# Two attention layers with quantised context, nearest-neighbour lookup and routed low-rank experts

A Trainium2 kernel in raw Bass, and a series of changes to it. Each change is traced through the code, then its result is given.

Each engine runs its own instruction stream inside one `nc.Block()`, and only named semaphores order one stream against another. The tensor engine writes the eight banks of `banks` with projections, transposes, scores and the distances of 16 point tiles, and `hold_clock` adds idle matmuls whose results are never used. The scalar engine quantises context chunks and copies banks to SBUF, signalling counters such as `prep_evac`, `PT_ready` and `rows_l1`. The vector engine searches each distance tile for its 16 nearest points and raises `dist_free` when a tile's buffer may be rewritten. GpSimd computes inverse deviations in `power` and the `hi_mask` flags by which `pick` selects gathered rows.

## The inputs

The reference program's inputs, by name, type and shape:

~~~text
x: float32 [2, 64, 1024]
ctx_4096: float32 [2, 1024, 1024]
L0_xattn_x1_scale: float32 [1]
L0_xattn_x1_zp: float32 [1]
L0_xattn_x2_scale: float32 [1]
L0_xattn_x2_zp: float32 [1]
L0_attn_wq: float32 [1024, 1024]
L0_attn_bq: float32 [1024]
L0_attn_wk: float32 [1024, 256]
L0_attn_bk: float32 [256]
L0_attn_wv: float32 [1024, 256]
L0_attn_bv: float32 [256]
L0_ffn_A: float32 [64, 16, 1024]
L0_ffn_B: float32 [64, 1024, 16]
L0_ffn_Wr: float32 [64, 1024]
L1_xattn_affine_w: float32 [16]
L1_xattn_affine_b: float32 [1]
L1_attn_Wq: float32 [1024, 1024]
L1_attn_Wk: float32 [1024, 256]
L1_attn_Wv: float32 [1024, 256]
L1_attn_Wo: float32 [1024, 1024]
L1_ffn_route_w: float32 [8, 1024]
L1_ffn_A: float32 [8, 16, 1024]
L1_ffn_Bw: float32 [8, 1024, 16]
~~~

## The kernel

This version passes the check below. Parts that the changes do not touch are left out, as marked.

~~~python
from contextlib import ExitStack
import numpy as np
import concourse.bass as bass
from concourse import mybir
F32 = mybir.dt.float32
BF16 = mybir.dt.bfloat16
U32 = mybir.dt.uint32
ALU = mybir.AluOpType
ACT = mybir.ActivationFunctionType
AX = mybir.AxisListType
P = 128
NB = 2
S = 64
D = 1024
KT = D // P
HALF = 512
H, KV, DH = 32, 8, 32
DKV = KV * DH
NPTS = 1024
NN = 16
TILES = NB * NPTS // P
KROWS = 24
FEAT = 56
LO, HI = 128, 8
EXPERTS, RANK = 64, 16
EXP1 = 8
SCALING0 = 2.0
QMAX = 255.0
QMID = 128.0
EPS = 1e-5
ATTN_SCALE = float(1.0 / np.sqrt(np.float32(DH)))
LOWEST = -3.0e38
U8 = mybir.dt.uint8
PAIRS = TILES // 2
PICKS = ((0, 2), (2, 4), (4, 5), (5, 6), (6, 7), (7, 8))
GROUPS = ((0, 8), (8, 12), (12, 14), (14, 16))
LOW_BANK = (7, 4, 5, 3)
NORM_BANK = (4, 2, 2, 2, 2)
MASKED = -1.0e30
NORM_OF = (0, 1, 2, 4, 5)
CHUNKS = tuple((i // 4, 2 * (i % 4), 2) for i in range(7)) + ((1, 6, 1), (1, 7, 1))
C_ID, C_COS, C_SIN, C_MASK, C_IOTA, C_PCOL, C_SELJ, C_SELK = 0, 128, 160, 192, 256, 264, 265, 273
C_ALL = 289
def shape_constants():
# ... lines 45 to 50 left out
    c[:, C_COS:C_COS + DH] = np.tile(np.cos(ang), (1, 2))
    c[:, C_SIN:C_SIN + DH] = np.concatenate([-np.sin(ang), np.sin(ang)], axis=1)
    c[:, C_MASK:C_MASK + S] = np.where(np.arange(S)[None, :] <= pos[:, None], 0.0, MASKED)
    c[:, C_IOTA:C_IOTA + HI] = np.arange(HI)
    c[:, C_PCOL] = np.arange(P)
    f = np.arange(P) % S
# ... lines 57 to 59 left out
    c[:, C_SELK:C_SELK + NN] = (f // 4)[:, None] == np.arange(NN)[None, :]
    return c
def build(nc, A, out):
    with ExitStack() as ctx:
        sems = {}
        def sem(name):
            if name not in sems:
                sems[name] = ctx.enter_context(nc.semaphore(name))
            return sems[name]
        def sb(name, shape, dt=F32):
            return ctx.enter_context(nc.sbuf_tensor(name, shape, dt))
# ... lines 71 to 80 left out
        vsb = sb("vsb", [P, NB, DKV])
        hi_mask = sb("hi_mask", [P, TILES * NN, HI], U8)
        knn_d = sb("knn_d", [P, NPTS])
        knn_rows = sb("knn_rows", [P, KT * (EXP1 + P)])
# ... lines 85 to 99 left out
        hif = sb("hif", [P, TILES * NN])
        loT = sb("loT", [P, len(GROUPS), P], BF16)
        rt = sb("rt", [P, 6 * EXPERTS])
        tbl = bufZ[:, 0:192].rearrange("p (t c) -> p t c", t=3)
# ... lines 104 to 109 left out
        xout = bufX[:, 0:D]
        ident = cst[:, C_ID:C_ID + P]
        cosb = cst[:, C_COS:C_COS + DH]
        sinb = cst[:, C_SIN:C_SIN + DH]
        maskb = cst[:, C_MASK:C_MASK + S]
        iota8 = cst[:, C_IOTA:C_IOTA + HI]
        pcol = cst[:, C_PCOL:C_PCOL + 1]
        idle_pat = cst[:, C_ID:C_ID + P].bitcast(BF16)
        s1, z1, s2, z2 = (scal[:, i:i + 1] for i in range(4))
        r1, r2, d1, d2, ss = (sc2[:, i:i + 1] for i in range(5))
        banks = ctx.enter_context(nc.psum_tensor("banks", [P, 4 * NPTS], F32))
        pair = [banks[:, NPTS * i:NPTS * (i + 1)] for i in range(4)]
        def expert_out(h, i):
            return bank[i + h][:, :].rearrange("p (q i) -> p i q", i=8)
        def dist_buf(t):
            return pair[1 if t in (1, 3, 14) else 0]
        bank = [pair[i // 2][:, (i % 2) * HALF:(i % 2 + 1) * HALF] for i in range(8)]
        c2 = arc[:, :].bitcast(BF16).rearrange("p (b k n) -> p b k n", b=NB, k=KT)
        BT = arc[:, :].rearrange("p (c n) -> p c n", c=KT)
        Wo = arc[:, :].rearrange("p (k n) -> p k n", k=KT)
        AT = ard[:, :].rearrange("p (k n) -> p k n", k=KT)
        Wq1 = ard[:, :].rearrange("p (k n) -> p k n", k=KT)
        W0 = are[:, :].rearrange("p (k n) -> p k n", k=KT)
        Wkv1 = are[:, 8192:12288].rearrange("p (k n) -> p k n", k=KT)
        LOb = [are[:, 0:8192].bitcast(BF16), ring[:, :].bitcast(BF16)]
        a1raw = bufX[:, 0:D]
        b1raw = bufX[:, D:2 * D].rearrange("p (k i r) -> p k i r", k=EXP1, i=8)
        rwraw = bufY[0:EXP1, D:2 * D]
        wrraw = ard[0:EXPERTS, 0:1024]
        slot = [ring[:, 2048 * i:2048 * i + 2048] for i in range(4)]
        quant = bufZ[:, 0:1024].bitcast(U8).rearrange("p (i n) -> p i n", i=2)
        quant_x = bufZ[:, 1024:1280].bitcast(U8)
        def ctx_chunk(i):
            b, k, n = CHUNKS[i]
            return (ard if b else ring)[:, k * D:(k + n) * D]
        bias = bufY[0:1, 0:1536]
        c1T = xnT[:, :].bitcast(BF16).rearrange("p (k b m) -> p k b m", k=KT, b=NB)
# ... lines 147 to 149 left out
        PT = bufX[:, :].rearrange("p (r c m) -> p r c m", r=4, c=4)
        PT_AT = (0, 3, 1, 2)
        def half_of(u):
            return pair[u % 2][:, :].rearrange("p (r m) -> p r m", r=2)[:, :, 256 * (u // 2):256 * (u // 2) + 256]
        BT1 = bperm[:, :]
        permuted = [(are if u < 4 else ring)[:, 1024 * (u % 4):1024 * (u % 4) + 1024] for u in range(8)] + [bperm[:, :]]
        knn_L, knn_R = ([knn_rows[32 * b:32 * b + KROWS, HALF * i:HALF * (i + 1)].bitcast(BF16) for b in range(NB)]
                        for i in range(2))
# ... lines 158 to 162 left out
        FEAT_PAIR = (3, 2)
        w1T = knn_rows[:, 0:KT * (EXP1 + P)].rearrange("p (k n) -> p k n", k=KT)
        def layer_weights(l):
            if l == 0:
                return (lambda k, h: W0[:, k, h * HALF:(h + 1) * HALF], lambda k: W0[:, k, D:D + DKV],
                        lambda k: W0[:, k, D + DKV:D + 2 * DKV])
            return (lambda k, h: Wq1[:, k, h * HALF:(h + 1) * HALF], lambda k: Wkv1[:, k, 0:DKV],
                    lambda k: Wkv1[:, k, DKV:2 * DKV])
        ctx_v = A["ctx_4096"].rearrange("b (k p) n -> b p k n", p=P)
        out_v = out.rearrange("b s d -> (b s) d")
        lo_scratch = nc.dram_tensor("lo_scratch", (NB, P, P), BF16, kind="Internal").ap()
        block = ctx.enter_context(nc.Block())
        @block.sync
        def _(sp):
            def load(dst, src, name):
                sp.dma_start(dst, src).then_inc(sem(name), 16)
            for b in range(NB):
                load(pts[:, 0:2, b * 8:b * 8 + 8], A["ctx_4096"][b, 0:2, :].rearrange("c (p i) -> p c i", p=P), "ld_xy")
            def load_ctx(i):
                b, k, n = CHUNKS[i]
                load(ctx_chunk(i).rearrange("p (k n) -> p k n", k=n), ctx_v[b, :, k:k + n, :], f"ld_ctx{i}")
            sp.wait_ge(sem("ld_cst"), 16)
            for i in range(len(CHUNKS)):
                load_ctx(i)
            for n, (o, w) in (("L0_attn_bq", (0, D)), ("L0_attn_bk", (D, DKV)), ("L0_attn_bv", (D + DKV, DKV))):
# ... lines 188 to 208 left out
            def low_rows(i):
                t0, t1 = GROUPS[i]
                b, r = t0 // 8, slice((t0 % 8) * NN, (t0 % 8) * NN + (t1 - t0) * NN)
                sp.wait_ge(sem("loT_ready"), i + 1)
# ... lines 213 to 221 left out
            load(Wq1, A["L1_attn_Wq"].rearrange("(k p) n -> p k n", p=P), "ld_wq")
            for i in range(1, len(GROUPS)):
                low_rows(i)
            sp.wait_ge(sem("picked"), 5)
            load(Wo, A["L1_attn_Wo"].rearrange("(k p) n -> p k n", p=P), "ld_wo")
            for h in range(2):
                sp.wait_ge(sem("out_ready"), h + 1)
                sp.dma_start(out_v[:, h * HALF:(h + 1) * HALF], xout[:, h * HALF:(h + 1) * HALF]).then_inc(sem("stored"), 16)
            sp.wait_ge(sem("stored"), 32)
        @block.tensor
        def _(pe):
            mm, tp = nc.tensor.matmul, nc.tensor.transpose
            def dist(t):
                b, u, n4 = t // 8, (t // 4) % 2, t % 4
                if t % 8 == 0:
                    pe.wait_ge(sem(f"rows_l{b}"), 1)
                    pe.wait_ge(sem(f"rows_r{b}"), 1)
                if t == 14:
                    pe.wait_ge(sem("prep_evac"), 32)
                elif t >= 5:
                    pe.wait_ge(sem("dist_free"), 14 if t == 15 else t)
                elif t >= 2:
                    pe.wait_ge(sem("dist_free"), t - 1)
                q = knn_L[b].rearrange("r (u i n) -> r u n i", u=2, n=4)[:, u, n4, :]
                for h in range(2):
                    m = mm(dist_buf(t)[:, h * HALF:(h + 1) * HALF], q, knn_R[b][:, h * HALF:(h + 1) * HALF],
                           start=True, stop=True)
                m.then_inc(sem("dist_ready"), 1)
            def hold_clock(n, bk, low=0):
                for _ in range(n):
                    mm(bank[bk][low:P, 0:2 * P], idle_pat[:, low:P], idle_pat[:, :], start=True, stop=True)
            def transpose_points(b):
                for i in range(8):
                    m = tp(pair[FEAT_PAIR[b]][0:FEAT, i * P:(i + 1) * P], feat[:, 8 * b + i, :], ident)
                m.then_inc(sem(f"points{b}_filled"), 1)
            def transpose_x(n):
                for h in range(2):
                    pe.wait_ge(sem("xn_ready"), 2 * NORM_OF[n] + h + 1)
                    for k in range(4 * h, 4 * h + 4):
                        m = tp(bank[NORM_BANK[n] + h][:, (k % 4) * P:(k % 4 + 1) * P], xn[:, k * P:(k + 1) * P], ident)
                    m.then_inc(sem("xnT_filled"), 1)
            def prep(g, bk):
                s, j = (g // 4) % 4, g % 4
                if g >= 16:
                    pe.wait_ge(sem("perm_ready"), (g - 16) // 2 + 1)
                elif j == 0:
                    pe.wait_ge(sem(f"ld_a{s}"), 16)
                for q in range(4):
                    if g < 16:
                        k, c = 2 * j + q // 2, q % 2
                        src = slot[s][:, c * D + k * P:c * D + (k + 1) * P]
                    else:
                        o = (g % 2) * HALF + q * P
                        src = permuted[(g - 16) // 2][:, o:o + P]
                    m = tp(bank[bk][:, q * P:(q + 1) * P], src, ident)
                m.then_inc(sem("prep_filled"), 1)
            def preps(first, n, banks, at=()):
                for i in range(n):
                    if i in at:
                        dist(at[i])
                    if i >= len(banks):
                        pe.wait_ge(sem("prep_evac"), first + i - len(banks) + 1)
                    prep(first + i, banks[i % len(banks)])
            def transpose_q(l):
                pe.wait_ge(sem("rope_done"), 3 * l + 2)
                for h in range(2):
                    for c in range(4):
                        m = tp(bank[2 + h][:, c * P:(c + 1) * P], bufX[:, (4 * h + c) * P:(4 * h + c + 1) * P], ident)
                    m.then_inc(sem("qT_filled"), 1)
            def transpose_k(l):
                pe.wait_ge(sem("rope_done"), 3 * l + 3)
                for a in range(2):
                    m = tp(bank[6][:, a * P:(a + 1) * P], bufX[:, D + a * P:D + (a + 1) * P], ident)
                m.then_inc(sem("kT_filled"), 1)
            qkv_out = [bank[4], bank[5], bank[6][:, 0:DKV], bank[7][:, 0:DKV]]
            def add_bias(g):
                k0, n = ((0, HALF), (HALF, HALF), (D, DKV), (D + DKV, DKV))[g]
                mm(qkv_out[g], onesr[:, :], bias[:, k0:k0 + n], start=True, stop=False)
# ... lines 300 to 311 left out
            def transpose_low(i):
                t0, t1 = GROUPS[i]
                pe.wait_ge(sem("lo_ready"), i + 1)
                tp(bank[LOW_BANK[i]][0:(t1 - t0) * NN, 0:P], lof[:, t0 * NN:t1 * NN], ident).then_inc(sem("loT_filled"), 1)
            def second_attention():
                wq, wk, wv = layer_weights(1)
                def project(o, w, ks, filled):
                    for k in ks:
                        m = mm(o, xnTk[:, k, :], w(k), start=(k == 0), stop=(k == KT - 1))
                    if ks[-1] == KT - 1:
                        m.then_inc(sem(filled), 1)
                def queries_transposed(a):
                    pe.wait_ge(sem("rope_done"), 5 + a)
                    for c in range(4):
                        m = tp(bank[4 + a][:, c * P:(c + 1) * P], bufX[:, (4 * a + c) * P:(4 * a + c + 1) * P], ident)
                    m.then_inc(sem("qT_filled"), 1)
                def scores(u):
                    a, rp = u // 2, u % 2
                    pe.wait_ge(sem("qkT_ready"), 5 + a)
                    for r2 in range(2):
                        r = 2 * rp + r2
                        for j in range(4):
                            for b in range(NB):
                                m = mm(bank[r][S * b:S * b + S, (4 * a + j) * S:(4 * a + j + 1) * S],
                                       qT[32 * r:32 * r + 32, 4 * a + j, S * b:S * b + S],
                                       kTt[32 * r:32 * r + 32, a, S * b:S * b + S], start=True, stop=True)
                    m.then_inc(sem("scores_filled"), 1)
                def probs_transposed(u):
                    pe.wait_ge(sem("probs_ready"), 4 + u + 1)
                    for c in range(4):
                        o = 256 * (u // 2) + c % 2 * P
                        m = tp(bank[2 * (u % 2) + c // 2][:, o:o + P], bufY[:, u * HALF + c * P:u * HALF + (c + 1) * P], ident)
                    m.then_inc(sem("PT_filled"), 1)
# ... lines 345 to 359 left out
                def heads_transposed(a):
                    pe.wait_ge(sem("heads_ready"), a + 1)
                    for c in range(4):
                        m = tp(bank[0 if a else 4][:, c * P:(c + 1) * P], xn[:, (4 * a + c) * P:(4 * a + c + 1) * P], ident)
                    m.then_inc(sem("oT_filled"), 1)
                def out_projection(h, cs):
                    for c in cs:
                        m = mm(bank[4 + h][:, :], xnTk[:, c, :], Wo[:, c, h * HALF:(h + 1) * HALF], start=(c == 0), stop=(c == KT - 1))
                    if cs[-1] == KT - 1:
                        m.then_inc(sem("wo_filled"), 1)
# ... lines 370 to 404 left out
                pe.wait_ge(sem("oT_ready"), 2)
                for h in range(2):
                    out_projection(h, range(4, KT))
            def attention(l, at, prep_a, prep_b):
                qkv(l, at)
                if prep_a:
                    pe.wait_ge(sem("ld_wr"), 16)
                    pe.wait_ge(sem("qk_copied"), 2)
                    for k in range(KT):
                        m = tp(bank[4][:, k * EXPERTS:(k + 1) * EXPERTS], wrraw[:, k * P:(k + 1) * P],
                               ident[0:EXPERTS, 0:EXPERTS])
                    m.then_inc(sem("wrT_filled"), 1)
                    preps(*prep_a, {7: 9})
                    pe.wait_ge(sem("prep_evac"), prep_a[0] + prep_a[1])
                if l == 0:
                    transpose_q(l)
                    transpose_k(l)
                pe.wait_ge(sem("qkT_ready"), 3 * (l + 1))
                def scores(r):
                    for a in range(2):
                        for j in range(4):
                            for b in range(NB):
                                m = mm(bank[2 + r][S * b:S * b + S, (4 * a + j) * S:(4 * a + j + 1) * S],
                                       qT[32 * r:32 * r + 32, 4 * a + j, S * b:S * b + S],
                                       kTt[32 * r:32 * r + 32, a, S * b:S * b + S], start=True, stop=True)
                    m.then_inc(sem("scores_filled"), 1)
                def probs_transposed(r):
                    pe.wait_ge(sem("probs_ready"), 4 * l + r + 1)
                    for c in range(4):
                        m = tp(bank[2 + r][:, c * P:(c + 1) * P], bufY[:, r * HALF + c * P:r * HALF + (c + 1) * P], ident)
                    m.then_inc(sem("PT_filled"), 1)
                for r in range(4):
                    scores(r)
                    hold_clock(3, 6)
                dist(10)
                hold_clock(3, 6)
                pe.wait_ge(sem("v_ready"), 4)
                preps(*prep_b)
                probs_transposed(0)
                pe.wait_ge(sem("prep_evac"), prep_b[0] + prep_b[1])
                pe.wait_ge(sem("v_ready"), 4 * (l + 1))
                for r in range(4):
                    if r < 3:
                        probs_transposed(r + 1)
                    pe.wait_ge(sem("PT_ready"), 4 * l + r + 1)
                    for c in range(4):
                        g = 4 * (c // 2) + r
                        o = (2 * g + c % 2) * DH
                        for dup in range(2):
                            for b in range(NB):
                                m = mm(bank[(2 if r // 2 else 6) + dup][S * b:S * b + S, o:o + DH],
                                       PT[S * dup:S * dup + S, r, c, S * b:S * b + S],
                                       vsb[S * dup:S * dup + S, b, g * DH:(g + 1) * DH], start=True, stop=True)
                    if r % 2:
                        m.then_inc(sem("attn_filled"), 1)
            pe.wait_ge(sem("ones_set"), 1)
            pe.wait_ge(sem("ld_scal"), 64)
            mm(bank[4][:, 0:4], onesr[:, :], scale_row, start=True, stop=True).then_inc(sem("scal_spread"), 1)
            pe.wait_ge(sem("ld_cst"), 16)
            pe.wait_ge(sem("feat_ones"), 3)
# ... lines 465 to 475 left out
                for k in range(KT):
                    m = mm(bank[7][:, b:b + 1], c1T[:, k, b, :], c1T[:, k, 1 - b, S * b:S * b + 1], start=(k == 0), stop=(k == KT - 1))
            m.then_inc(sem("xsum_filled"), 1)
            for i, (b, k0, n) in enumerate(CHUNKS):
                if k0 == 0 and b == 1:
                    pe.wait_ge(sem("xsum_read"), NB)
                pe.wait_ge(sem("c2_ready"), i + 1)
                for k in range(k0, k0 + n):
                    for h in range(2):
                        m = mm(bank[4 + 2 * b + h][:, :], c1T[:, k, b, :], c2[:, b, k, h * HALF:(h + 1) * HALF],
                               start=(k == 0), stop=(k == KT - 1))
                if k == KT - 1:
                    m.then_inc(sem("xattn0_filled"), 1)
                if i == 3:
                    dist(3)
            pe.wait_ge(sem("sum0_free"), 1)
            transpose_points(1)
            dist(4)
            pe.wait_ge(sem("dist_free"), 4)
            hold_clock(10, 2)
            pe.wait_ge(sem("ld_bias"), 48)
            pe.wait_ge(sem("rows_l1"), 1)
            pe.wait_ge(sem("rows_r1"), 1)
            add_bias(0)
            add_bias(1)
            hold_clock(10, 2)
            pe.wait_ge(sem("stats_ready"), 2)
            add_bias(2)
            add_bias(3)
            hold_clock(9, 2)
            transpose_x(1)
            pe.wait_ge(sem("xnT_ready"), 6)
            attention(0, {(0, 4): 5, (1, 3): 6, (2, 2): 7, (3, 6): 8}, (0, 8, (2, 3, 5)), (8, 2, (6, 7)))
            preps(10, 6, (4, 5))
            transpose_x(2)
            pe.wait_ge(sem("xnT_ready"), 8)
            pe.wait_ge(sem("prep_evac"), 16)
            for k in range(KT):
                m = mm(bank[6][:, 0:EXPERTS], xnTk[:, k, :], wrT[:, k, :], start=(k == 0), stop=(k == KT - 1))
# ... lines 515 to 547 left out
            pe.wait_ge(sem("loT_ready"), 2)
            hold_clock(24, 4)
            pe.wait_ge(sem("xn_ready"), 8)
            pe.wait_ge(sem("wsel_ready"), 1)
            for hi in range(HI):
                m = mm(bank[6][:, 8 * hi:8 * hi + 8], xn[:, hi * LO:(hi + 1) * LO], wsel[:, 24:32], start=True, stop=True)
            m.then_inc(sem("table_filled"), 1)
# ... lines 555 to 557 left out
            R = bufY[:, 0:D].rearrange("p (u m j) -> p u j m", u=2, j=4)
            def rows_transposed(u):
                pe.wait_ge(sem("picked"), len(PICKS) if u else 4)
                for j in range(4):
                    m = tp(bank[4 + u][:, j * P:(j + 1) * P], R[:, u, j, :], ident)
                m.then_inc(sem("mixed_filled"), 1)
            for p in range(PAIRS):
                b = p // 4
                if p == 2:
                    pe.wait_ge(sem("dist_free"), TILES)
                elif p == 3:
                    pe.wait_ge(sem("loT_ready"), 4)
                pe.wait_ge(sem(f"onehot_set{p}"), 1)
                if p >= 4:
                    pe.wait_ge(sem("picked"), 1 if p < 6 else 2)
                for g in (2 * p, 2 * p + 1):
                    if g == 15:
                        rows_transposed(0)
                    for kk in range(NN):
                        blk = (g % 8) * NN + kk
                        for part in range(3):
                            m = mm(bank[(g + 4) % 8][:, kk * 32:(kk + 1) * 32], LOb[b][:, blk * P:(blk + 1) * P],
                                   tpart[:, part, 32 * b:32 * b + 32], start=(part == 0), stop=(part == 2))
                m.then_inc(sem("gather_filled"), 1)
            hold_clock(10, 6)
            rows_transposed(1)
            pe.wait_ge(sem("ld_f1"), 48)
            for h in range(2):
                for k in range(4):
                    m = tp(bank[2 + h][:, k * P:(k + 1) * P], a1raw[:, (4 * h + k) * P:(4 * h + k + 1) * P], ident)
                m.then_inc(sem("f1_filled"), 1)
            pe.wait_ge(sem("perm_ready"), 9)
            for h in range(2):
                for i in range(4):
                    m = tp(bank[6 + h][:, i * P:(i + 1) * P], permuted[8][:, (4 * h + i) * P:(4 * h + i + 1) * P], ident)
                m.then_inc(sem("f1_filled"), 1)
            for k in range(KT):
                m = tp(bank[0][:, k * EXP1:(k + 1) * EXP1], rwraw[:, k * P:(k + 1) * P], ident[0:EXP1, 0:EXP1])
            m.then_inc(sem("f1_filled"), 1)
            hold_clock(8, 1)
            pe.wait_ge(sem("f1_evac"), 2)
            transpose_x(3)
            pe.wait_ge(sem("f1_evac"), 5)
            pe.wait_ge(sem("xnT_ready"), 10)
            second_attention()
            hold_clock(26, 2)
            transpose_x(4)
            pe.wait_ge(sem("xnT_ready"), 12)
            for k in range(KT):
                m = mm(bank[6][:, 0:EXP1 + P], xnTk[:, k, :], w1T[:, k, :], start=(k == 0), stop=(k == KT - 1))
            m.then_inc(sem("h1_filled"), 1)
            hold_clock(12, 2)
            pe.wait_ge(sem("wh_ready"), 1)
            tp(bank[7][:, 0:P], xn[:, 0:P], ident).then_inc(sem("whT_filled"), 1)
# ... lines 612 to 616 left out
        def _(act):
            cp = nc.scalar.copy
            def scale_ctx(i):
                act.wait_ge(sem(f"ld_ctx{i}"), 16)
                if i >= 2:
                    act.wait_ge(sem("c2_ready"), i - 1)
                nc.scalar.activation(quant[:, i % 2, 0:CHUNKS[i][2] * D], ctx_chunk(i), ACT.Relu, bias=z2, scale=r2)\
                    .then_inc(sem("ctx_quant"), 1)
            def permute(u):
                if u < 8:
# ... lines 627 to 630 left out
                    src = slot[u // 2][:, 1024 * (u % 2):1024 * (u % 2) + 1024].rearrange("p (k i r) -> p i k r", k=8, i=8)
                else:
                    src = b1raw.rearrange("p k i r -> p i k r")
                cp(permuted[u].rearrange("p (i k r) -> p i k r", i=8, k=8), src).then_inc(sem("perm_ready"), 1)
            def evac_preps(first, n, banks):
                for i in range(n):
                    g, bk = first + i, banks[i % len(banks)]
                    act.wait_ge(sem("prep_filled"), g + 1)
                    s, j = (g // 4) % 4, g % 4
                    if g < 16:
                        dst = AT[:, 2 * j:2 * j + 2, 256 * s:256 * s + 256]
                        src = bank[bk][:, :].rearrange("p (k n) -> p k n", k=2)
                    else:
                        dst = BT[:, 2 * s + j // 2, (j % 2) * HALF:(j % 2 + 1) * HALF]
                        src = bank[bk][:, :]
                    cp(dst, src).then_inc(sem("prep_evac"), 1)
            def attention(l, prep_a, prep_b):
                if prep_a:
# ... lines 649 to 651 left out
                def evac_v():
                    act.wait_ge(sem("qkv_done"), l + 1)
                    for b in range(NB):
                        for dup in range(2):
                            cp(vsb[S * dup:S * dup + S, b, :], bank[7][S * b:S * b + S, 0:DKV]).then_inc(sem("v_ready"), 1)
# ... lines 657 to 662 left out
                def exponentials(r):
                    act.wait_ge(sem("scores_shifted"), 4 * l + r + 1)
                    p = bufY[:, r * HALF:(r + 1) * HALF]
                    nc.scalar.activation(p, p, ACT.Exp, scale=ATTN_SCALE).then_inc(sem("probs_ready"), 1)
                def evac_probs(r):
                    act.wait_ge(sem("PT_filled"), 4 * l + r + 1)
                    cp(bufX[:, r * HALF:(r + 1) * HALF], bank[2 + r][:, :]).then_inc(sem("PT_ready"), 1)
# ... lines 670 to 678 left out
            def load(dst, src, name):
                act.dma_start(dst, src).then_inc(sem(name), 16)
# ... lines 681 to 684 left out
            def evac_points(b, i):
                act.wait_ge(sem(f"points{b}_filled"), 1)
                cp((knn_R if i else knn_L)[b].rearrange("r (p i) -> r p i", i=8),
                   pair[FEAT_PAIR[b]][32 * i:32 * i + KROWS, :].rearrange("r (i p) -> r p i", i=8))\
                    .then_inc(sem(f"rows_{'lr'[i]}{b}"), 1)
            act.wait_ge(sem("parts_ready"), 1)
# ... lines 691 to 702 left out
                act.wait_ge(sem("xnT_filled"), h + 1)
                for b in range(NB):
                    src = bank[NORM_BANK[0] + h][:, :].rearrange("p (k m) -> p k m", k=4)[:, :, S * b:S * b + S]
                    cp(c1T[:, 4 * h:4 * h + 4, b, S * b:S * b + S], src).then_inc(sem("xnT_ready"), 1)
            for i in range(3, 6):
                scale_ctx(i)
            def column_sums(b):
                act.wait_ge(sem("xattn0_filled"), b + 1)
                o, s = S * b, S * (1 - b)
                for h in range(2):
                    nc.scalar.activation(bufX[o:o + S, h * HALF:(h + 1) * HALF], bank[4 + 2 * b + h][s:s + S, :],
                                         ACT.Copy, scale=sc2[s:s + S, 2:3]).then_inc(sem("colsum_ready"), 1)
            column_sums(0)
            for i in range(6, len(CHUNKS)):
                scale_ctx(i)
            column_sums(1)
            evac_points(1, 0)
            evac_points(1, 1)
            def evac_stage(n):
                for h in range(2):
                    act.wait_ge(sem("xnT_filled"), 2 * n + h + 1)
                    cp(xnT[:, h * HALF:(h + 1) * HALF], bank[NORM_BANK[n] + h][:, :]).then_inc(sem("xnT_ready"), 1)
            evac_stage(1)
            for i, (o, n) in enumerate(((0, HALF), (HALF, HALF), (0, DKV))):
                act.wait_ge(sem("k_filled") if i == 2 else sem("q_filled"), 1 if i == 2 else i + 1)
                if i == 2:
                    act.wait_ge(sem("rope_done"), 1)
                cp(xn[:, o:o + n], bank[4 + i][:, 0:n]).then_inc(sem("qk_copied"), 1)
            attention(0, (0, 8, (2, 3, 5)), (8, 2, (6, 7)))
            evac_preps(10, 6, (4, 5))
            evac_stage(2)
            def evac_low(i):
                n = (GROUPS[i][1] - GROUPS[i][0]) * NN
                act.wait_ge(sem("loT_filled"), i + 1)
                cp(loT[0:n, i, :], bank[LOW_BANK[i]][0:n, 0:P]).then_inc(sem("loT_ready"), 1)
# ... lines 738 to 748 left out
            def onehot(n, q):
                act.wait_ge(sem(f"row_done{q}"), 16)
                a = LOb[q // 4][:, 4096 * (q % 4):4096 * (q % 4) + 4096]
                nc.scalar.activation(a, a, ACT.Square, bias=pcol, scale=-1.0).then_inc(sem("squared"), 1)
                act.wait_ge(sem("squared"), n + 1)
                nc.scalar.activation(a, a, ACT.Relu, bias=1.0, scale=-1.0).then_inc(sem(f"onehot_set{q}"), 1)
# ... lines 755 to 772 left out
            def queries(a):
                act.wait_ge(sem("qT_filled"), 3 + a)
                cp(bufZ[:, a * HALF:(a + 1) * HALF], bank[4 + a][:, :]).then_inc(sem("qkT_ready"), 1)
            def exponentials(u):
                act.wait_ge(sem("scores_shifted"), 4 + u + 1)
                p = bufY[:, u * HALF:(u + 1) * HALF]
                nc.scalar.activation(p, p, ACT.Exp, scale=ATTN_SCALE).then_inc(sem("probs_ready"), 1)
            def evac_probs(u):
                act.wait_ge(sem("PT_filled"), 4 + u + 1)
                cp(bufX[:, PT_AT[u] * HALF:(PT_AT[u] + 1) * HALF].rearrange("p (r m) -> p r m", r=2),
                   half_of(u)).then_inc(sem("PT_ready"), 1)
            def evac_heads(a):
                act.wait_ge(sem("oT_filled"), a + 1)
                cp(xnT[:, a * HALF:(a + 1) * HALF], bank[0 if a else 4][:, :]).then_inc(sem("oT_ready"), 1)
            act.wait_ge(sem("kT_filled"), 2)
            cp(bufZ[:, D:D + 2 * P], bank[6][:, 256:512]).then_inc(sem("qkT_ready"), 1)
# ... lines 789 to 810 left out
        def _(dve):
            v = nc.vector
            chain = [0]
            def link(ins):
                chain[0] += 1
                ins.then_inc(sem("dve_chain"), 1)
                dve.wait_ge(sem("dve_chain"), chain[0])
            def statistics(h, view=None):
                return v.bn_stats(stats[:, h, :], x[:, h * HALF:(h + 1) * HALF] if view is None else view)
            def centre(n, parts=2):
                v.bn_aggr(mv[:, :], stats[:, 0:parts, :]).then_inc(sem("stats_ready"), 1)
                dve.wait_ge(sem("stats_ready"), n + 1)
                for h in range(2):
                    c = slice(h * HALF, (h + 1) * HALF)
                    v.tensor_scalar(xn[:, c], x[:, c], mv[:, 0:1], None, ALU.subtract).then_inc(sem("xn_ready"), 1)
            def normalise(n, meanwhile=None, parts=2):
# ... lines 827 to 830 left out
                for h in range(2):
                    c = slice(h * HALF, (h + 1) * HALF)
                    ins = v.tensor_scalar(xn[:, c], x[:, c], mv[:, 0:1], rstd[:, 0:1], ALU.subtract, ALU.mult)
                    ins.then_inc(sem("xn_ready" if n else "xn_normal"), 1)
                return ins
            def first_max(t):
                dve.wait_ge(sem("dist_ready"), t + 1)
                v.max(v8[:, 0, :], dist_buf(t)).then_inc(sem("max_done"), 1)
            def first_index(t):
                dve.wait_ge(sem("max_done"), 2 * t + 1)
                v.max_index(idx[:, t, 0:8], v8[:, 0, :], dist_buf(t))
            def take_out(t):
                if t:
                    dve.wait_ge(sem("tile_done"), t)
                v.match_replace(knn_d[:, :], v8[:, 0, :], dist_buf(t), LOWEST).then_inc(sem("dist_free"), 1)
            def second_max(t):
                dve.wait_ge(sem("dist_free"), t + 1)
                v.max(v8[:, 1, :], knn_d[:, :]).then_inc(sem("max_done"), 1)
            def second_index(t):
                dve.wait_ge(sem("max_done"), 2 * t + 2)
                v.max_index(idx[:, t, 8:16], v8[:, 1, :], knn_d[:, :]).then_inc(sem("tile_done"), 1)
            def advance(t):
                second_max(t)
                first_max(t + 1)
                second_index(t)
                first_index(t + 1)
                take_out(t + 1)
            def index_parts(i):
                t0, t1 = GROUPS[i]
                c = slice(t0 * NN, t1 * NN)
                ib = idx[:, t0:t1, :].rearrange("p t k -> p (t k)")
                dve.wait_ge(sem("tile_done"), t1)
                v.tensor_scalar(lo_part[:, c], ib, LO - 1, None, ALU.bitwise_and)
                link(v.tensor_scalar(hi_part[:, c], ib, 7, None, ALU.logical_shift_right))
                v.tensor_copy(lof[:, c], lo_part[:, c]).then_inc(sem("lo_ready"), 1)
            def onehot(q):
                b, c = q // 4, q % 4
                dve.wait_ge(sem(f"row_done{q}"), 16)
                a = LOb[b][:, 4096 * c:4096 * c + 4096]
                v.tensor_scalar(a, a, pcol, None, ALU.is_equal).then_inc(sem(f"onehot_set{q}"), 1)
# ... lines 871 to 876 left out
                def table(t, w):
                    return t.unsqueeze(1).unsqueeze(1).to_broadcast([P, nr, g, w])
# ... lines 879 to 950 left out
            def left_rows():
                dve.wait_ge(sem("points0_filled"), 1)
                v.tensor_copy(knn_L[0].rearrange("r (p i) -> r p i", i=8),
                              pair[FEAT_PAIR[0]][0:KROWS, :].rearrange("r (i p) -> r p i", i=8)).then_inc(sem("rows_l0"), 1)
            normalise(0, left_rows)
            def sums():
# ... lines 957 to 976 left out
            for b in range(NB):
# ... lines 978 to 998 left out
                if b == 0:
                    ins.then_inc(sem("sum0_free"), 1)
            link(ins)
            normalise(1, lambda: second_max(3))
# ... lines 1003 to 1014 left out
            centre(2, parts=4)
            second_index(9)
            first_index(10)
            take_out(10)
# ... lines 1019 to 1027 left out
            link(v.tensor_tensor(sel, s2_, s, ALU.not_equal))
            index_parts(0)
            dve.wait_ge(sem("route_exp"), 1)
            link(v.tensor_tensor(G, ex, sel, ALU.mult))
            link(v.tensor_reduce(sc2[:, 9:10], G, AX.X, ALU.add))
            link(v.reciprocal(sc2[:, 10:11], sc2[:, 9:10]))
            link(v.tensor_scalar(sc2[:, 11:12], sc2[:, 10:11], SCALING0, rstd[:, 0:1], ALU.mult, ALU.mult))
            second_max(10)
            first_max(11)
            def gated(h):
                dve.wait_ge(sem("h0_filled"), h + 1)
                if h == 0:
                    dve.wait_ge(sem("xnT_ready"), 8)
                v.tensor_tensor(xn[:, h * HALF:(h + 1) * HALF].rearrange("p (e r) -> p e r", r=RANK),
                                bank[4 + h][:, :].rearrange("p (e r) -> p e r", r=RANK),
                                G[:, 32 * h:32 * h + 32].unsqueeze(2).to_broadcast([P, 32, RANK]), ALU.mult)\
                    .then_inc(sem("hg_ready"), 1)
            gated(0)
            second_index(10)
            first_index(11)
            take_out(11)
            second_max(11)
            first_max(12)
            gated(1)
            second_index(11)
            first_index(12)
            take_out(12)
            second_max(12)
            index_parts(1)
            def mixed_experts(h):
                dve.wait_ge(sem("ffn0_filled"), h + 1)
                xv = x[:, h * HALF:(h + 1) * HALF]
                link(v.scalar_tensor_tensor(out=xv, in0=bank[6 + h][:, :], scalar=sc2[:, 11:12], in1=xv, op0=ALU.mult, op1=ALU.add))
                return statistics(h)
            first_max(13)
            second_index(12)
            first_index(13)
            take_out(13)
            second_max(13)
            first_max(14)
            second_index(13)
            index_parts(2)
            first_index(14)
            take_out(14)
            second_max(14)
            first_max(15)
            second_index(14)
            first_index(15)
            mixed_experts(0)
            take_out(15)
            second_max(15)
            link(mixed_experts(1))
            centre(3)
            dve.wait_ge(sem("wsel_set"), 1)
            dve.wait_ge(sem("rstd_ready"), 4)
            v.tensor_scalar(wsel[:, 24:32], wsel[:, 16:24], rstd[:, 0:1], None, ALU.mult).then_inc(sem("wsel_ready"), 1)
            second_index(15)
            index_parts(3)
            dve.wait_ge(sem("table_filled"), 1)
            link(v.tensor_copy(tbl[:, 0, :].rearrange("p (b h j) -> p h b j", b=NB, h=HI),
                               bank[6][:, 0:64].rearrange("p (h b j) -> p h b j", h=HI, b=NB)))
            link(v.tensor_copy(tpart[:, 0, :], tbl[:, 0, :]))
            link(v.tensor_tensor(tbl[:, 1, :], tbl[:, 0, :], tpart[:, 0, :], ALU.subtract))
            link(v.tensor_copy(tpart[:, 1, :], tbl[:, 1, :]))
            link(v.tensor_tensor(tbl[:, 2, :], tbl[:, 1, :], tpart[:, 1, :], ALU.subtract))
            v.tensor_copy(tpart[:, 2, :], tbl[:, 2, :]).then_inc(sem("table_ready"), 1)
            R = bufY[:, 0:D].rearrange("p (u b n k j) -> p u b n k j", u=2, b=NB, n=4, k=NN)
            def pick(p0, p1):
                b, u, n4 = p0 // 4, (p0 // 2) % 2, 2 * (p0 % 2)
                m = 2 * NN * (p1 - p0)
                to = R[:, u, b, n4:n4 + 2 * (p1 - p0), :, :].rearrange("p n k j -> p (n k) j")
                o = NPTS * ((p0 + 2) % 4)
                got = banks[:, o:o + m * 32].rearrange("p (m h j) -> p m h j", h=HI, j=4)
                at = hi_mask[:, 2 * NN * p0:2 * NN * p1, :]
                dve.wait_ge(sem("gather_filled"), p1)
                for h in range(HI):
                    ins = v.copy_predicated(to, at[:, :, h:h + 1].to_broadcast([P, m, 4]), got[:, :, h, :])
                    if h < HI - 1:
                        link(ins)
                ins.then_inc(sem("picked"), 1)
            dve.wait_ge(sem("hi_mask_set"), HI * len(GROUPS))
            def neighbours(u):
                dve.wait_ge(sem("mixed_filled"), u + 1)
                xs = x[:, :].rearrange("p (j u m) -> p u j m", j=4, u=2)[:, u]
                link(v.scalar_tensor_tensor(out=xs, in0=bank[4 + u][:, :].rearrange("p (j m) -> p j m", j=4), scalar=scal[:, 20:21],
                                            in1=xs, op0=ALU.add, op1=ALU.add))
                return statistics(u, xs)
            onehot(2)
            onehot(3)
            onehot(4)
            onehot(5)
            pick(*PICKS[0])
            pick(*PICKS[1])
            pick(*PICKS[2])
            pick(*PICKS[3])
            pick(*PICKS[4])
# ... lines 1124 to 1140 left out
            def divide(a):
# ... lines 1142 to 1148 left out
                v.tensor_tensor(xn[:, a * HALF:(a + 1) * HALF].rearrange("p (s u d) -> p u s d", s=8, u=2),
                                pair[3][:, :].rearrange("p (u a s d) -> p u a s d", u=2, a=2, s=8)[:, :, a],
                                rden[:, a].unsqueeze(3).to_broadcast([P, 2, 8, DH]), ALU.mult).then_inc(sem("heads_ready"), 1)
            dve.wait_ge(sem("k_filled"), 2)
# ... lines 1153 to 1189 left out
        def _(pool):
# ... lines 1191 to 1196 left out
            def power(n):
                pool.wait_ge(sem("stats_ready"), n + 1)
                g.tensor_scalar(veps[:, :], mv[:, 1:2], EPS, None, ALU.add).then_inc(sem("veps_ready"), 1)
                pool.wait_ge(sem("veps_ready"), n + 1)
                g.tensor_tensor(rstd[:, 0:1], veps[:, :], rstd[:, 1:2], ALU.pow).then_inc(sem("rstd_ready"), 1)
# ... lines 1202 to 1220 left out
                def table(t, w):
                    return t.unsqueeze(1).unsqueeze(1).to_broadcast([P, nr, g, w])
# ... lines 1223 to 1231 left out
            def high_masks(i):
# ... lines 1233 to 1237 left out
                for h in range(HI):
                    g.tensor_scalar(hi_mask[:, c, h], hif[:, c], float(h), None, ALU.is_equal).then_inc(sem("hi_mask_set"), 1)
            power(2)
            for i in range(3):
# ... lines 1242 to 1246 left out
_INS = ["x", "ctx_4096", "L0_xattn_x1_scale", "L0_xattn_x1_zp", "L0_xattn_x2_scale", "L0_xattn_x2_zp",
# ... lines 1248 to 1250 left out
def kernel(**inputs):
# ... lines 1252 to 1255 left out
    for name in _INS + ["consts"]:
        a = shape_constants() if name == "consts" else np.ascontiguousarray(inputs[name])
        arrays[f"in_{name}"] = a
        args[name] = nc.dram_tensor(f"in_{name}", a.shape, mybir.dt.from_np(a.dtype), kind="ExternalInput").ap()
    out = nc.dram_tensor("out", (NB, S, D), F32, kind="ExternalOutput").ap()
# ... lines 1261 to 1264 left out
~~~

## The check

Each version is built for the chip and then run in the instruction-level simulator with its race detector on. The run must end, and the outputs must be finite and agree with the reference within bounds. A version can fail by a data race (a PSUM bank conflict among them), a semaphore race, a deadlock, NaN or inf, wrong values, a read of memory that it has not written, or a refusal by the build. The simulator fills memory that was never written with NaN and refuses most reads of bytes that still belong to an earlier tile.

## Change 1, to the kernel above

~~~diff
--- before.py
+++ after.py
@@ -435,7 +435,7 @@
                     m.then_inc(sem("PT_filled"), 1)
                 for r in range(4):
                     scores(r)
-                    hold_clock(3, 6)
+                    hold_clock(4, 6)
                 dist(10)
                 hold_clock(3, 6)
                 pe.wait_ge(sem("v_ready"), 4)
@@ -446,6 +446,8 @@
                 for r in range(4):
                     if r < 3:
                         probs_transposed(r + 1)
+                    if r < 3:
+                        hold_clock(4, 2 if r else 6)
                     pe.wait_ge(sem("PT_ready"), 4 * l + r + 1)
                     for c in range(4):
                         g = 4 * (c // 2) + r
@@ -488,14 +490,16 @@
                     m.then_inc(sem("xattn0_filled"), 1)
                 if i == 3:
                     dist(3)
-            pe.wait_ge(sem("sum0_free"), 1)
-            transpose_points(1)
+                if i == 5:
+                    pe.wait_ge(sem("sum0_free"), 1)
+                    transpose_points(1)
             dist(4)
+            pe.wait_ge(sem("rows_l1"), 1)
+            pe.wait_ge(sem("rows_r1"), 1)
+            hold_clock(12, 5)
             pe.wait_ge(sem("dist_free"), 4)
             hold_clock(10, 2)
             pe.wait_ge(sem("ld_bias"), 48)
-            pe.wait_ge(sem("rows_l1"), 1)
-            pe.wait_ge(sem("rows_r1"), 1)
             add_bias(0)
             add_bias(1)
             hold_clock(10, 2)
@@ -579,7 +583,7 @@
                             m = mm(bank[(g + 4) % 8][:, kk * 32:(kk + 1) * 32], LOb[b][:, blk * P:(blk + 1) * P],
                                    tpart[:, part, 32 * b:32 * b + 32], start=(part == 0), stop=(part == 2))
                 m.then_inc(sem("gather_filled"), 1)
-            hold_clock(10, 6)
+            hold_clock(34, 6)
             rows_transposed(1)
             pe.wait_ge(sem("ld_f1"), 48)
             for h in range(2):
@@ -715,9 +719,9 @@
             column_sums(0)
             for i in range(6, len(CHUNKS)):
                 scale_ctx(i)
-            column_sums(1)
             evac_points(1, 0)
             evac_points(1, 1)
+            column_sums(1)
             def evac_stage(n):
                 for h in range(2):
                     act.wait_ge(sem("xnT_filled"), 2 * n + h + 1)
~~~

The change adds and lengthens `hold_clock` runs, issues `transpose_points(1)` inside the chunk loop, and puts `evac_points(1, ...)` ahead of `column_sums(1)`. Two things are to be checked: whether `sum0_free` and `points1_filled` can both arrive with the engines in this order and `pair[2]` already read, and whether `bank[2]` and `bank[6]` hold nothing unread when the new `hold_clock(4, 2 if r else 6)` writes them.

`sum0_free` is raised at `if b == 0`, ahead of the pass for batch 1. Batch 0's matmuls end at chunk 3, which raises `xattn0_filled` to 1 for `column_sums(0)`. Behind the transposes, which raise `points1_filled`, the only signal left in the loop is the second `xattn0_filled`, from chunk 8, whose printed taker is `column_sums(1)`. The scalar queue runs `column_sums(0)`, `scale_ctx` 6 to 8, `evac_points(1, ...)`, `column_sums(1)`; no wait in chunks 6 to 8 names `rows_l1` or `rows_r1`, so no circle closes. The transposes still stand directly behind `sum0_free`, and `hold_clock(12, 5)` follows both row waits.

At r = 0 the run writes `bank[6]` behind `prep_evac` 10, which covers the prep there, and ahead of that trip's outputs. At r = 1 and 2 it writes `bank[2]`. `evac_probs(0)` read that bank before `PT_ready` reached 1, awaited at r = 0, and outputs reach `bank[2]` only after the run of r = 2.

`hold_clock(34, 6)` follows `rows_transposed(0)`, whose wait for `picked` 4 covers the pick (5, 6) of `pair[3]`.

Verdict: it passes the check.

Result: the version passed the check.

## Change 2, to the kernel above

~~~diff
--- before.py
+++ after.py
@@ -488,9 +488,13 @@
                     m.then_inc(sem("xattn0_filled"), 1)
                 if i == 3:
                     dist(3)
-            pe.wait_ge(sem("sum0_free"), 1)
-            transpose_points(1)
+                if i == 5:
+                    pe.wait_ge(sem("sum0_free"), 1)
+                    transpose_points(1)
             dist(4)
+            pe.wait_ge(sem("rows_l1"), 1)
+            pe.wait_ge(sem("rows_r1"), 1)
+            hold_clock(12, 5)
             pe.wait_ge(sem("dist_free"), 4)
             hold_clock(10, 2)
             pe.wait_ge(sem("ld_bias"), 48)
~~~

The change issues `transpose_points(1)` after chunk 5 instead of after the loop, and adds waits on `rows_l1` and `rows_r1` followed by `hold_clock(12, 5)`. Two things are to be checked: whether `sum0_free` can arrive without anything the tensor engine issues after chunk 5, and whether `pair[2]` keeps the transposed points until both `evac_points(1, ...)` copies have read them.

`sum0_free` is raised on the vector engine at `if b == 0`, ahead of the pass for batch 1. Batch 0 occupies chunks 0 to 3, and chunk 3 raises `xattn0_filled` to 1, which is all that `column_sums(0)` awaits. In the loop after the transposes the tensor engine sends one signal, the second `xattn0_filled` at chunk 8, and its printed taker is `column_sums(1)`. The transposes and whatever follows the loop already stood behind `sum0_free` in the kernel above. The earlier wait therefore holds back nothing that batch 0's pass needs.

`transpose_points(1)` fills `pair[2]`, which is `bank[4]` and `bank[5]`. Chunks 6 to 8 have b = 1 and write `bank[6]` and `bank[7]`, so their accumulation and the points share no bank. `dist(4)` writes `pair[0]`. The next write to `pair[2]` is `hold_clock(12, 5)`, behind the waits for `rows_l1` and `rows_r1`, each raised by one `evac_points(1, ...)` copy. Those copies follow `column_sums(1)`, whose `xattn0_filled` 2 comes from chunk 8, issued before the row waits. The points stay until read.

Verdict: it passes the check.

Result: the version passed the check.

## Change 3, on top of change 1

~~~diff
--- before.py
+++ after.py
@@ -417,8 +417,10 @@
                     preps(*prep_a, {7: 9})
                     pe.wait_ge(sem("prep_evac"), prep_a[0] + prep_a[1])
                 if l == 0:
+                    hold_clock(5, 5)
                     transpose_q(l)
                     transpose_k(l)
+                    hold_clock(6, 5)
                 pe.wait_ge(sem("qkT_ready"), 3 * (l + 1))
                 def scores(r):
                     for a in range(2):
@@ -492,14 +494,15 @@
                     dist(3)
                 if i == 5:
                     pe.wait_ge(sem("sum0_free"), 1)
-                    transpose_points(1)
+                    hold_clock(12, 5)
+            transpose_points(1)
             dist(4)
-            pe.wait_ge(sem("rows_l1"), 1)
-            pe.wait_ge(sem("rows_r1"), 1)
             hold_clock(12, 5)
             pe.wait_ge(sem("dist_free"), 4)
             hold_clock(10, 2)
             pe.wait_ge(sem("ld_bias"), 48)
+            pe.wait_ge(sem("rows_l1"), 1)
+            pe.wait_ge(sem("rows_r1"), 1)
             add_bias(0)
             add_bias(1)
             hold_clock(10, 2)
~~~

The change adds `hold_clock` runs on `bank[5]` around the first attention's transposes and after the `sum0_free` wait, returns `transpose_points(1)` to after the loop, and moves the `rows_l1` and `rows_r1` waits lower. Two things are to be checked: whether `bank[5]` has no unread data at the runs inside `attention`, and whether the points in `pair[2]` stay intact until both `evac_points(1, ...)` copies finish.

The scalar engine copies `bank[4 + i]` into `xn`, and the wait for `qk_copied` 2 covers `bank[5]`. `preps(*prep_a, {7: 9})` then puts g = 2 and 5 there, and the wait for `prep_evac` 8 covers both evacuations. `transpose_q` writes `bank[2]` and `bank[3]`, `transpose_k` writes `bank[6]`, and `scores(3)` overwrites `bank[5]` later. Both runs in `attention` find no unread data.

`transpose_points(1)` puts points i = 4 to 7 into `bank[5]` and raises `points1_filled`. `evac_points(1, 0)` waits for that signal alone and reads 24 partitions across all 1024 columns of `pair[2]`. Meanwhile the tensor engine issues `dist(4)`, which waits for `dist_free` 3 from the vector engine, and then `hold_clock(12, 5)`, which writes columns 0 to 255 of `bank[5]` on 128 partitions. The waits for `rows_l1` and `rows_r1` now come after that run, below `ld_bias`. Nothing orders the run against the scalar copies. The Trainium skill's page "PSUM — Partial Sum Buffer" says such accesses to one bank and quadrant are not arbitrated, and the run also destroys points i = 4 and 5.

Verdict: it fails with a data race.

Result: the version failed with a data race.

~~~text
PsumBankConflict: PSUM bank conflict (core 0): Activation READ(banks) and the earlier PE WRITE(banks) both use PSUM bank 5, partitions 0-31, and nothing orders them: the earlier instruction is PE instruction #107 and engine Activation is only synchronized with PE instructions through #93. Two engines may not access one 2048-byte PSUM bank within the same 32-partition quadrant at the same time, reads included and whether or not their bytes overlap (here partitions 0-127 on PE and 0-23 on Activation): the bank is one single-ported RAM per partition and the hardware does not arbitrate. On trn2 the NEFF runs to completion and NRT reports TRAINIUM_NC_ERROR_TYPE_PSUM_COLLISION (NRT_EXEC_COMPLETED_WITH_ERR, code 1004), a colliding read can return corrupted data and a colliding Activation or DVE write is mostly dropped; measured for every pairing of a PE write, an Activation read or write and a DVE read or write in one block, clean across quadrants and across banks. Order the two with a semaphore wait, or put them on different banks. (neuron-cc's scheduler fences such pairs, in a pass concourse does not run; Tile serializes the accesses to each PSUM bank.)
[cut]
~~~

## Change 4, on top of change 1

~~~diff
--- before.py
+++ after.py
@@ -417,8 +417,10 @@
                     preps(*prep_a, {7: 9})
                     pe.wait_ge(sem("prep_evac"), prep_a[0] + prep_a[1])
                 if l == 0:
+                    hold_clock(5, 5)
                     transpose_q(l)
                     transpose_k(l)
+                    hold_clock(6, 5)
                 pe.wait_ge(sem("qkT_ready"), 3 * (l + 1))
                 def scores(r):
                     for a in range(2):
~~~

The change adds `hold_clock(5, 5)` before `transpose_q` and `hold_clock(6, 5)` after `transpose_k` in the first attention. Two things are to be checked: whether the waits on `qk_copied` and `prep_evac` cover every reader of `bank[5]` before the first run writes it, and whether `bank[5]` holds no live data from the second run until `preps(10, 6, (4, 5))` writes it.

The second scalar copy of `q`, `cp(xn[:, o:o + n], bank[4 + i][:, 0:n])` with i = 1, reads `bank[5]` and raises `qk_copied` to 2, which the tensor engine awaits before `preps(*prep_a, {7: 9})`. Those preps cycle through banks 2, 3 and 5, so g = 2 and g = 5 land in `bank[5]`, and `evac_preps` raises `prep_evac` once per tile. The wait for `prep_evac` at 0 + 8 = 8 stands directly ahead of `hold_clock(5, 5)`, so every reader has finished.

Between the two runs `transpose_q` writes `bank[2]` and `bank[3]` and `transpose_k` writes `bank[6]`. After `hold_clock(6, 5)` the next writer of `bank[5]` is `scores(3)`. Its 16 matmuls cover eight 64-column blocks on both partition halves with `start=True`, and matmuls finish in program order by the Trainium skill's page "TensorE: Matmul & The Clock Gate". The bank then does carry scores and transposed probabilities, but no later run in `attention` names bank 5. `evac_probs(3)` reads it before `PT_ready` 4, awaited at r = 3, ahead of `preps(10, 6, (4, 5))`.

Verdict: it passes the check.

Result: the version passed the check.

## Change 5, to the kernel above

~~~diff
--- before.py
+++ after.py
@@ -1081,8 +1081,7 @@
             dve.wait_ge(sem("wsel_set"), 1)
             dve.wait_ge(sem("rstd_ready"), 4)
             v.tensor_scalar(wsel[:, 24:32], wsel[:, 16:24], rstd[:, 0:1], None, ALU.mult).then_inc(sem("wsel_ready"), 1)
-            second_index(15)
-            index_parts(3)
+            second_max(15)
             dve.wait_ge(sem("table_filled"), 1)
             link(v.tensor_copy(tbl[:, 0, :].rearrange("p (b h j) -> p h b j", b=NB, h=HI),
                                bank[6][:, 0:64].rearrange("p (h b j) -> p h b j", h=HI, b=NB)))
@@ -1091,6 +1090,8 @@
             link(v.tensor_copy(tpart[:, 1, :], tbl[:, 1, :]))
             link(v.tensor_tensor(tbl[:, 2, :], tbl[:, 1, :], tpart[:, 1, :], ALU.subtract))
             v.tensor_copy(tpart[:, 2, :], tbl[:, 2, :]).then_inc(sem("table_ready"), 1)
+            second_index(15)
+            index_parts(3)
             R = bufY[:, 0:D].rearrange("p (u b n k j) -> p u b n k j", u=2, b=NB, n=4, k=NN)
             def pick(p0, p1):
                 b, u, n4 = p0 // 4, (p0 // 2) % 2, 2 * (p0 % 2)
@@ -1105,7 +1106,7 @@
                     if h < HI - 1:
                         link(ins)
                 ins.then_inc(sem("picked"), 1)
-            dve.wait_ge(sem("hi_mask_set"), HI * len(GROUPS))
+            dve.wait_ge(sem("hi_mask_set"), len(GROUPS))
             def neighbours(u):
                 dve.wait_ge(sem("mixed_filled"), u + 1)
                 xs = x[:, :].rearrange("p (j u m) -> p u j m", j=4, u=2)[:, u]
~~~

The change puts a second `second_max(15)` where `second_index(15)` and `index_parts(3)` stood, moves those two behind the table parts, and lowers the `hi_mask_set` threshold to `len(GROUPS)`. Two things are to be checked: whether `second_index(15)` reads `v8` only after the repeated `second_max(15)` has written it, and whether every part of `hi_mask` that `pick` reads is written once `hi_mask_set` reaches that threshold.

Each `first_max` and `second_max` raises `max_done` by one, so the first `second_max(15)` brings it to 32, the value `second_index(15)` awaits. The repeat is the 33rd and that wait does not cover it. Five `link(...)` calls lie between, however, each waiting on a vector instruction issued after the repeat. The Trainium skill's page "VectorE: DVE Perf Modes" says even one intervening operation removes the stale read. `knn_d` is unchanged since `take_out(15)`, so `v8` holds the same values.

`high_masks(i)` raises `hi_mask_set` once per `h`, eight times per group, 32 in all. `len(GROUPS)` is 4, reached with only half of one group's eight masks. Of other engines' signals, `pick` itself awaits `gather_filled` alone. The last entry of `PICKS`, (7, 8), reads columns 224 to 255, the group (14, 16). `index_parts(3)` produces that group's high parts after the vector engine's waits for `wsel_set` and `rstd_ready`, so those waits cannot vouch for its masks either. `gather_filled` comes from the tensor engine, which awaits no mask in any printed line. The last `pick` reads `hi_mask` unordered against GpSimd's writes.

Verdict: it fails with a data race.

Result: the version failed with a data race.

~~~text
RaceCondition: Single-core race (core 0)
READ(hi_mask) without proper synchronization with prior op WRITE(hi_mask) which is Pool instruction #72, but this READ is only synchronized with Pool instructions through #70.
Prior Instruction I-2924 :  PL TensorScalarPtr wait:S[hi_float]>=4 out=[dt.uint8@hi_mask_set+1792:[[2048, 128], [8, 32]]] in=[dt.float32@hif_set+224:[[256, 128], [1, 32]], 0] op0=AluOpType.is_equal reverse0=False op1=AluOpType.bypass reverse1=False apply_transpose=False is_tensor_scalar_addr=False is_scalar_tensor_tensor=False is_tensor_tensor_scan=False negate_second_output=False  update:S[hi_mask_set]++1
[cut]
~~~

## Change 6, on top of change 4

~~~diff
--- before.py
+++ after.py
@@ -437,7 +437,7 @@
                     m.then_inc(sem("PT_filled"), 1)
                 for r in range(4):
                     scores(r)
-                    hold_clock(4, 6)
+                    hold_clock(3, 6)
                 dist(10)
                 hold_clock(3, 6)
                 pe.wait_ge(sem("v_ready"), 4)
@@ -448,8 +448,6 @@
                 for r in range(4):
                     if r < 3:
                         probs_transposed(r + 1)
-                    if r < 3:
-                        hold_clock(4, 2 if r else 6)
                     pe.wait_ge(sem("PT_ready"), 4 * l + r + 1)
                     for c in range(4):
                         g = 4 * (c // 2) + r
@@ -721,9 +719,9 @@
             column_sums(0)
             for i in range(6, len(CHUNKS)):
                 scale_ctx(i)
+            column_sums(1)
             evac_points(1, 0)
             evac_points(1, 1)
-            column_sums(1)
             def evac_stage(n):
                 for h in range(2):
                     act.wait_ge(sem("xnT_filled"), 2 * n + h + 1)
~~~

The change shortens the `hold_clock` runs after the first attention's scores, removes those after `probs_transposed(r + 1)`, and puts `column_sums(1)` ahead of `evac_points(1, ...)` again. Two things are to be checked: whether `xattn0_filled` reaches 2 without needing `rows_l1` or `rows_r1`, and whether `pair[2]` keeps the points from `transpose_points(1)` until both later `evac_points(1, ...)` copies have read them.

`xattn0_filled` gets its second increment at chunk 8, where k equals `KT - 1` for batch 1. Up to there the loop's waits are `xsum_read`, `c2_ready`, `dist_free` inside `dist(3)`, and `sum0_free`; the waits for `rows_l1` and `rows_r1` come after `dist(4)`. On the scalar queue `scale_ctx` 6 to 8 stand ahead of `column_sums(1)`, so the context for chunks 6 to 8 is quantised before that engine blocks. `column_sums(1)` is then released without either row signal, and `evac_points(1, ...)` follows.

`transpose_points(1)` fills `bank[4]` and `bank[5]` after chunk 5. Chunks 6 to 8 write `bank[6]` and `bank[7]`, and `dist(4)` writes `pair[0]`. The first rewrite of `pair[2]` is `hold_clock(12, 5)`, behind `rows_l1` and `rows_r1`, one from each scalar copy. The copies start later than in the version it starts from, but that wait holds the tensor engine until they end.

The shortened and removed runs call `hold_clock`, which has no `then_inc`, so no count anywhere shifts.

Verdict: it passes the check.

Result: the version passed the check.
